# A change to a kernel

A Trainium2 kernel in raw Bass. Each change is traced through the code before it is run; then its result is given, and at the end why.

## The inputs

From the reference program:

~~~python
kernel_name = 'mk_prb_d1_jaxref_r8_3b51a7'
_drawn_inputs = setup_inputs
def setup_inputs(seed: int=0):
    np.random.seed(seed)
    _w = jnp.asarray
    def _L0_attn_setup():
        import jax, jax.numpy as jnp
        import numpy as np
        B, S, D, H = (2, 256, 256, 16)
        HD = D // H
        key = jax.random.key(seed)
        ks = jax.random.split(key, 5)
        scale = 0.02
        return {'hidden_states': jax.random.normal(ks[0], (B, S, D), dtype=jnp.float32), 'Wqkv_w': jax.random.normal(ks[1], (3 * D, D), dtype=jnp.float32) * scale, 'Wqkv_b': jax.random.normal(ks[2], (3 * D,), dtype=jnp.float32) * scale, 'out_w': jax.random.normal(ks[3], (D, D), dtype=jnp.float32) * scale, 'out_b': jax.random.normal(ks[4], (D,), dtype=jnp.float32) * scale}
    _L0_attn_in = _L0_attn_setup()
    def _L0_ffn_setup():
        import jax, jax.numpy as jnp
        import numpy as np
        CAP_FACTOR = 1.25
        MIN_CAPACITY = 4
        def _capacity(num_tokens, num_experts):
            cap = int(np.floor(CAP_FACTOR * num_tokens / num_experts))
            cap += cap % 2
            return max(cap, MIN_CAPACITY)
        key = jax.random.key(seed)
        k1, k2, k3, k4 = jax.random.split(key, 4)
        B, S, H, I, E = (4, 256, 256, 1024, 8)
        inputs = jax.random.normal(k1, (B, S, H), dtype=jnp.float32)
        gate_weight = jax.random.normal(k2, (E, H), dtype=jnp.float32) * np.sqrt(0.1 / H)
        wi = jax.random.normal(k3, (E, H, I), dtype=jnp.float32) * np.sqrt(0.1 / H)
        wo = jax.random.normal(k4, (E, I, H), dtype=jnp.float32) * np.sqrt(0.1 / I)
        return {'inputs': inputs, 'gate_weight': gate_weight, 'wi': wi, 'wo': wo}
    _L0_ffn_in = _L0_ffn_setup()
    _d = {'L0_attn_hidden_states': _L0_attn_in['hidden_states'], 'L0_attn_Wqkv_w': _L0_attn_in['Wqkv_w'], 'L0_attn_Wqkv_b': _L0_attn_in['Wqkv_b'], 'L0_attn_out_w': _L0_attn_in['out_w'], 'L0_attn_out_b': _L0_attn_in['out_b'], 'L0_ffn_gate_weight': _L0_ffn_in['gate_weight'], 'L0_ffn_wi': _L0_ffn_in['wi'], 'L0_ffn_wo': _L0_ffn_in['wo']}
    _x0 = _d['L0_attn_hidden_states']
    _d['L0_attn_hidden_states'] = jax.random.normal(jax.random.fold_in(jax.random.key(seed), 1), (4, 512, 256), dtype=_x0.dtype)
    del _x0
    return _d
def setup_inputs(seed=0):
    import zlib
    import numpy as np
    out = dict(_drawn_inputs(seed))
    spreads = {}
    factors = {'L0_attn_Wqkv_w': 8.0,
     'L0_attn_Wqkv_b': 7.451,
     'L0_attn_out_w': 5.837,
     'L0_attn_out_b': 12.34,
     'L0_ffn_gate_weight': 5.624,
     'L0_ffn_wi': 5.288,
     'L0_ffn_wo': 5.146}
    for name, (base, spread) in spreads.items():
        noise = np.random.default_rng([zlib.crc32(name.encode()), seed]).standard_normal(out[name].shape)
        drawn = base * np.exp(spread * noise) if base else spread * noise
        out[name] = jnp.asarray(drawn.astype(out[name].dtype))
    for name, factor in factors.items():
        out[name] = (out[name] * factor).astype(out[name].dtype)
    return out
~~~

## The kernel

This version passes the check below. Parts that the changes do not touch are left out, as marked.

~~~python
from contextlib import ExitStack
import concourse.bass as bass
from concourse import mybir
F32 = mybir.dt.float32
F32R = mybir.dt.float32r
BF16 = mybir.dt.bfloat16
I32 = mybir.dt.int32
ALU = mybir.AluOpType
ACT = mybir.ActivationFunctionType
AX_X = mybir.AxisListType.X
P = 128
HIGH, LOW = 0, 1
# ... lines 13 to 18 left out
def transformer_block(nc, x_in, wqkv_in, bqkv_in, wo_in, bo_in, gate_in, wi_in, wout_in, out):
    B, S, D = x_in.shape
    T = B * S
    NT = T // P
    TB = S // P
    KT = D // P
    H = 16
    HD = D // H
    E, _, FF = wi_in.shape
    CAP = int(1.25 * T / E)
    CAP += CAP % 2
    FT = FF // P
    HALF = FT // 2
    SLOTS = E * CAP
    EPS = 1e-5
    SCALE = float(HD) ** -0.5
    NTERM = len(Q_TERMS)
    MAX_ROW = NTERM * HD
    ROWS = MAX_ROW + 2
    HALF_ROWS = P // 2
    HG = 4
    HP = HG // 2
    BP = H // 2
    GROUPS = B * H // HG
    PAIRS = GROUPS // 2
    GPB = H // HG
    ROW_TILES = [(r, min(P, CAP - r)) for r in range(0, CAP, P)]
# ... lines 46 to 48 left out
    ROUTE_TILES = (NT // 2, NT)
# ... lines 50 to 58 left out
    STACK = BP * S
# ... lines 60 to 62 left out
    assert S == 4 * P and D == 2 * P and FT == 8 and len(ROW_TILES) == 3 and GPB == 4 and HG * HD * 2 == P
    ctx = ExitStack()
    with ctx:
# ... lines 66 to 71 left out
        def place(name, shape, dtype, at=None):
            size = 2 if dtype == BF16 else 4
            for n in shape[1:]:
                size *= n
            size = (size + 31) // 32 * 32
            offset = cursor[0] if at is None else at
            tensor = nc.alloc_sbuf_tensor_at(name, shape, dtype, offset=base + offset)
            if at is None:
                cursor[0] += size
                assert cursor[0] <= ARENA, (name, cursor[0])
            return tensor, offset + size
        def new(name, shape, dtype):
            return place(name, shape, dtype)[0]
        acc = new("acc", [P, NT, D], F32)
        xn = new("xn", [P, NT, D], F32)
        vg = new("vg", [P, NT, VG], F32)
        woT_h = new("woT_h", [P, KT, D], F32R)
        woT_l = new("woT_l", [P, KT, D], F32R)
        r_stack = cursor[0]
        stack = new("stack", [P, 2, 2, BP, S], F32R)
        xT_h, at = place("xT_h", [P, B, KT, S], F32R, r_stack)
        xT_l, at = place("xT_l", [P, B, KT, S], F32R, at)
        r_second = r_stack + 8 * STACK
        wi_h, at = place("wi_h", [P, KT, FF], F32R, r_second)
        wi_l, at = place("wi_l", [P, KT, FF], F32R, at)
        wo_h, at = place("wo_h", [P, FT, D], F32R, at)
        wo_l, at = place("wo_l", [P, FT, D], F32R, at)
        assert at == r_second + 8 * STACK
        r_probs = cursor[0]
        hidden, end = place("hidden", [P, FT, 2, CAP], F32R, r_probs)
        parts, at = place("parts", [P, RING, 2, S], F32R, r_probs)
        probs, cursor[0] = place("probs", [P, TB, HG, S], F32, r_probs)
        assert max(at, end) <= cursor[0]
        r_weights = cursor[0]
        wT_h = new("wT_h", [P, KT, 2 * D + VG], F32R)
        wT_l = new("wT_l", [P, KT, 2 * D + VG], F32R)
        w_rows = new("w_rows", [P, 3 * KT, D], F32)
        woT = place("woT", [P, KT, D], F32, r_weights + 2 * KT * (2 * D + VG) * 4)[0]
# ... lines 110 to 120 stand in the diff
        mpart, at = place("mpart", [P, 2, HG, 2, TB], F32R, at)
        rsum, at = place("rsum", [P, 2, S // 32], F32, at)
# ... lines 123 to 128 stand in the diff
        xd_even = new("xd_even", [P, 3, D], F32)
        xd = (xd_even, xd_odd)
        gate_rows = place("gate_rows", [E, D], F32, cursor[0])[0]
        xdT_h = new("xdT_h", [P, KT, CAP], F32R)
        xdT_l = new("xdT_l", [P, KT, CAP], F32R)
        wo_rows = new("wo_rows", [P, KT, D], F32)
        r_yT = cursor[0]
        yT = new("yT", [P, KT, CAP], F32)
        t_c, at = place("t_c", [P, NT, E], F32, r_yT)
        assert at <= cursor[0]
        r_rows = cursor[0]
        y_rows = new("y_rows", [P, 3, D], F32)
        bvb, at = place("bvb", [P, KT, P], F32, r_rows)
        assert at <= cursor[0]
        ident = new("ident", [P, P], F32)
        ones_r = new("ones_r", [2, S], F32)
        earlier = new("earlier", [P, P], BF16)
        onesb = new("onesb", [P, P], BF16)
        tiles_before = new("tiles_before", [P, NT * E], BF16)
        countsb = new("countsb", [P, P], BF16)
        m_i = place("m_i", [P, NT * E], I32, r_probs)[0]
        m_low = place("m_low", [P, NT * E], I32, r_probs + 4 * NT * E)[0]
        m_same = place("m_same", [P, NT * E], F32, r_probs + 8 * NT * E)[0]
        m_later = place("m_later", [P, NT * E], F32, r_probs + 12 * NT * E)[0]
        b_rows = new("b_rows", [3 * KT, P], F32)
        b_cols = new("b_cols", [P, 3 * KT], F32)
        bias = new("bias", [P, D], F32)
        stats = new("stats", [P, TB, 6], F32)
        mv = new("mv", [P, B, TB, 2], F32)
        vare = new("vare", [P, B, TB], F32)
        rstd = new("rstd", [P, B, TB], F32)
        descend = new("descend", [P, E], F32)
        starts = new("starts", [P, E], F32)
        onehb = new("onehb", [P, NT, E], BF16)
# ... lines 163 to 176 left out
        ps = ctx.enter_context(nc.psum_tensor("ps", [P, 8, 512], F32))
        parts_d = nc.dram_tensor("parts_scratch", [B, 2, 2, D, S], F32).ap()
# ... lines 179 to 200 left out
        s_h, s_gelu, s_gh, s_gl = sem("s_h"), sem("s_gelu"), sem("s_gh"), sem("s_gl")
# ... lines 202 to 206 left out
        s_vz, s_vslot = sem("s_vz"), sem("s_vslot")
        s_smax, s_red, s_mhi, s_msplit = sem("s_smax"), sem("s_red"), sem("s_mhi"), sem("s_msplit")
        s_mT, s_mev = sem("s_mT"), sem("s_mev")
        d_mrow = [sem("d_mrow0"), sem("d_mrow1")]
        s_st, s_exp, s_pv = sem("s_st"), sem("s_exp"), sem("s_pv")
        s_pt, s_rs, s_ctx = sem("s_pt"), sem("s_rs"), sem("s_ctx")
        s_cT, s_cTh, s_cTl, s_prj = sem("s_cT"), sem("s_cTh"), sem("s_cTl"), sem("s_prj")
        s_last_pt, s_last_rs = sem("s_last_pt"), sem("s_last_rs")
        s_last_ctx, s_last_cT = sem("s_last_ctx"), sem("s_last_cT")
        s_last_op, s_last_acc = sem("s_last_op"), sem("s_last_acc")
        s_woh, s_wol = sem("s_woh"), sem("s_wol")
# ... lines 218 to 230 left out
        MAXED = GROUPS - 2
        SCORES_AT = (0, 2, 4, 5, 7, 9, 11, 14)
        MAXIMA_AT = (1, 3, 6, 8, 10, 12, 13, 15)
        def place_of_scores(g, k):
            return 16 * g + SCORES_AT[k] if g < MAXED else 16 * MAXED + 8 * (g - MAXED) + k
        def place_of_max(g, c):
            return 16 * (g - 2) + MAXIMA_AT[c]
        def scored(at):
            if at >= 16 * MAXED:
                return True, 8 * MAXED + at - 16 * MAXED + 1
            g, r = divmod(at, 16)
# ... lines 242 to 250 left out
        def first_pair(g):
            return g % GPB // 2 * HG + g % 2
        def head_pair(g, pr, half, is_k, rows):
            lo = half * HALF_ROWS
            return stack[lo:lo + rows, g // GPB % 2, int(is_k), first_pair(g) + 2 * pr, :]
# ... lines 256 to 258 left out
        assert FIRST_OF[E] == 16
# ... lines 260 to 266 left out
        def load_rows(eng, e):
            rows = xd[e % 2]
# ... lines 269 to 272 left out
            eng.dma_start(rows[:, 0:2, :], xd_d[bass.ds(e * CAP, 2 * P), :].rearrange("(t p) d -> p t d", p=P)
                          ).then_inc(rows_sem(e), 16)
            eng.dma_start(rows[0:CAP - 2 * P, 2, :], xd_d[bass.ds(e * CAP + 2 * P, CAP - 2 * P), :]
# ... lines 276 to 280 left out
        def _(sp):
# ... lines 282 to 293 left out
            def store_rows(e):
                sp.wait_ge(s_yr, 2 * e + 2)
                sp.dma_start(yd_d[bass.ds(e * CAP, 2 * P), :].rearrange("(t p) d -> p t d", p=P), y_rows[:, 0:2, :]
                             ).then_inc(d_y, 16)
                sp.dma_start(yd_d[bass.ds(e * CAP + 2 * P, CAP - 2 * P), :], y_rows[0:CAP - 2 * P, 2, :]).then_inc(d_y, 16)
# ... lines 299 to 301 left out
            for n in range(N_QK):
                b, m = divmod(n, QK_TILES)
# ... lines 304 to 325 left out
            def load_max(g):
                sp.wait_ge(s_mev, g + 1)
                for pr in range(HP):
                    for half in range(2):
# ... lines 330 to 332 left out
                        sp.dma_start(dst.bitcast(F32), mrow[at:at + 2 * TB, g % 2, :].bitcast(F32)).then_inc(d_mrow[g % 2], 16)
            load_max(0)
            store_rows(E - 1)
            for g in range(1, GROUPS):
# ... lines 337 to 346 left out
        def _(pool):
# ... lines 348 to 358 left out
            for e in range(E):
                pool.memset(descend[:, e:e + 1], float(E - e)).then_inc(s_const, 1)
                pool.memset(starts[:, e:e + 1], float(e * CAP)).then_inc(s_const, 1)
# ... lines 362 to 365 left out
            pool.memset(xd_even[CAP - 2 * P:P, 2, :], 0.0).then_inc(s_pad, 1)
# ... lines 367 to 369 left out
            pool.dma_start(xd_d[0:SLOTS, :].rearrange("(p r) d -> p r d", r=per),
                           zeros[:, :].unsqueeze(1).to_broadcast([P, per, D])).then_inc(d_zero, 16)
# ... lines 372 to 392 left out
            pool.memset(xd_odd[CAP - 2 * P:P, 2, :], 0.0).then_inc(s_pad, 1)
# ... lines 394 to 396 left out
            def load_stack(p, sides=(0, 1)):
                b = p // 2
                for which in sides:
                    for r, part in enumerate((Q_TERMS, K_TERMS)[which]):
                        src = parts_d[b, which, part][p % 2 * P:(p % 2 + 1) * P, :].rearrange(
                            "(h m c) s -> h c m s", h=2, c=HD)
                        for half in range(2):
                            lo = half * HALF_ROWS
                            dst = stack[lo + r:lo + MAX_ROW:NTERM, b % 2, which, p % 2 * HG:(p % 2 + 1) * HG, :]
                            pool.dma_start(dst.bitcast(F32), src[half]).then_inc(d_stack[p % 4], 16)
            def load_ones(b):
                for half in range(2):
                    lo = half * HALF_ROWS + MAX_ROW
                    pool.dma_start(stack[lo:lo + 2, b % 2, 1, :, :].bitcast(F32), ones_r[:].unsqueeze(1).to_broadcast([2, BP, S])
                                   ).then_inc(d_ones[b % 2], 16)
            def expert(e):
                if e > 0:
                    split_low(3, e)
                if e < E - 1:
                    split_low(2, e + 1)
            def add_bias(b):
                pool.wait_ge(s_bias, 1)
                pool.wait_ge(s_comb, b + 1)
                tiles = slice(b * TB, (b + 1) * TB)
                pool.tensor_tensor(acc[:, tiles, :], acc[:, tiles, :], bias[:, :].unsqueeze(1).to_broadcast([P, TB, D]),
                                   ALU.add).then_inc(s_xb, 1)
            def split_max(g):
                u = g % 2
                pool.wait_ge(s_red, 8 * g + 8)
                if g > 1:
                    pool.wait_ge(s_mT, g - 1)
                maxima = negm[:, u, :].rearrange("p (j t) -> p j t", t=TB)
                pool.tensor_copy(mpart[:, u, :, 0, :], maxima).then_inc(s_mhi, 1)
                pool.wait_ge(s_mhi, g + 1)
                pool.tensor_tensor(mpart[:, u, :, 1, :], maxima, mpart[:, u, :, 0, :].bitcast(F32), ALU.subtract
                                   ).then_inc(s_msplit, 1)
            def copy_v(g):
                u = g % 2
                if g > 1:
                    pool.wait_ge(s_pv, TB * g - TB)
# ... lines 437 to 450 stand in the diff
            expert(0)
            for n in range(4):
                pool.wait_ge(d_parts[n], 16)
            split_output_weights()
            pool.memset(vslot[:], 0.0).then_inc(s_vz, 1)
            for e in range(1, E - 1):
                expert(e)
                if e in (1, 2):
                    load_stack(0, (e - 1,))
                if e == 2:
                    load_ones(0)
                if e in (4, 5):
                    load_stack(1, (e - 4,))
                if e == 2:
                    pool.memset(vslot[:, 0, :, :, HD:HD + 1], 1.0).then_inc(s_vz, 1)
                    pool.memset(vslot[:, 1, :, :, 0:1], 1.0).then_inc(s_vz, 1)
                if e == 5:
                    pool.wait_ge(s_vz, 3)
                    copy_v(0)
                    split_max(0)
            copy_v(1)
            expert(E - 1)
            def gather(b):
                for t in range(b * TB, (b + 1) * TB):
                    pool.indirect_dma_start(out=y_tok[:, t, :], out_offset=None, in_=yd_d,
                                            in_offset=bass.IndirectOffsetOnAxis(ap=from_slot[:, t:t + 1], axis=0)
                                            ).then_inc(d_gather[b], 16)
            def combine(b):
                tiles = slice(b * TB, (b + 1) * TB)
                pool.wait_ge(d_gather[b], 16 * TB)
                pool.tensor_tensor(y_tok[:, tiles, :], y_tok[:, tiles, :],
                                   weight[:, tiles].unsqueeze(2).to_broadcast([P, TB, D]), ALU.mult).then_inc(s_wy, 1)
                pool.wait_ge(s_wy, b + 1)
                pool.tensor_tensor(acc[:, tiles, :], acc[:, tiles, :], y_tok[:, tiles, :], ALU.add).then_inc(s_comb, 1)
            def accumulate(q, half):
                pool.wait_ge(s_prj, 2 * q + half + 1)
                pool.wait_ge(s_comb, q // 2 + 1)
                pool.wait_ge(s_xb, q // 2 + 1)
                if q % 2:
                    pool.wait_ge(s_acc, 2 * q - 1 + half)
                tiles = acc[:, q // 2 * TB + 2 * half:q // 2 * TB + 2 * half + 2, :]
                pool.tensor_tensor(tiles, prj[:, half, :].rearrange("p (i d) -> p i d", i=2), tiles, ALU.add
                                   ).then_inc(s_acc, 1)
            split_max(1)
            wait_used(pool, 3, E - 1)
            for n in range(4, RING):
                pool.wait_ge(d_parts[n], 16)
            load_stack(2)
            load_ones(1)
            for g in range(GROUPS):
                p, u = divmod(g, 2)
                if g == 1:
# ... lines 503 to 509 stand in the diff
                    gather(GATHER_AT.index(g))
                if u == 0 and 3 <= p + 2 < PAIRS:
                    if p > 1:
                        pool.wait_ge(s_exp, 16 * (p - 1))
# ... lines 514 to 521 stand in the diff
                if u == 1 and 1 <= p < PAIRS - 1:
                    accumulate(p - 1, 0)
                if u == 0 and p >= 2:
                    accumulate(p - 2, 1)
                if g + 2 < GROUPS:
                    split_max(g + 2)
                if 1 <= g < GROUPS - 1:
                    copy_v(g + 1)
        @block.scalar
        def _(act):
            act.dma_start(w_rows[:], wqkv_in.rearrange("(m p) d -> p m d", p=P)).then_inc(d_w, 16)
            act.dma_start(wo_rows[:], wo_in.rearrange("(m p) d -> p m d", p=P)).then_inc(d_w, 16)
            act.dma_start(gate_rows[:], gate_in).then_inc(d_w, 16)
            act.dma_start(b_rows[:], bqkv_in.rearrange("(m p) -> m p", p=P)).then_inc(d_w, 16)
            act.dma_start(bias[:], bo_in.rearrange("(a d) -> a d", a=1).to_broadcast([P, D])).then_inc(d_small, 16)
            def weight_banks():
                for kt in range(KT):
                    yield wT_h[:, kt, 512:512 + VG], ps[:, 4 + kt, 0:VG]
                for kt in range(KT):
                    yield wT_h[:, kt, 0:512], ps[:, 2 + kt, :]
                yield b_cols[:], ps[:, 7, 0:3 * KT]
            def root(b):
                act.wait_ge(s_var, b + 1)
                act.activation(vare[:, b, :], vare[:, b, :], ACT.Sqrt).then_inc(s_root, 1)
            act.wait_ge(s_warm, 1)
            def tokens_high(b):
                act.wait_ge(s_xT, b + 1)
                act.activation(xT_h[:, b, :, :], ps[:, XT_BANKS[b]:XT_BANKS[b] + 2, :], ACT.Copy).then_inc(s_xTh, 1)
            act.activation(warm[:], warm[:], ACT.Sqrt)
            root(0)
            for n, (dst, src) in enumerate(weight_banks()):
                act.wait_ge(s_wT, n + 1)
                act.activation(dst, src, ACT.Copy).then_inc(s_wTh, 1)
                if n == KT - 1:
                    tokens_high(0)
# ... lines 557 to 598 left out
            def first_rows_high():
                for kt in range(KT):
                    act.wait_ge(s_xdT0, kt + 1)
                    act.activation(xdT_h[:, kt, :], ps[:, row_bank(0) + kt, 0:CAP], ACT.Copy).then_inc(s_xdh0, 1)
            def rows_high(e):
# ... lines 604 to 606 left out
                act.activation(xdT_h[:], ps[:, row_bank(e):row_bank(e) + 2, 0:CAP], ACT.Copy).then_inc(s_xdh, 1)
# ... lines 608 to 612 left out
            def turn_max(g):
                act.wait_ge(s_mT, g + 1)
                act.activation(mrow[:, g % 2, :], ps[0:32, max_bank(g), 0:P], ACT.Copy).then_inc(s_mev, 1)
            def gelu(e, j):
                n = HALF * e + j
                pair = ps[:, HIDDEN_BANKS[j % 2]:HIDDEN_BANKS[j % 2] + 2, 0:CAP]
# ... lines 619 to 628 left out
            def expert(e):
# ... lines 630 to 638 left out
                else:
                    turn_max(0)
# ... lines 641 to 645 left out
                act.activation(yT[:], ps[:, 2:4, 0:CAP], ACT.Copy).then_inc(s_yT, 1)
            for e in range(E):
                expert(e)
            def take_context(q):
                act.wait_ge(s_cT, q + 1)
                if q > 0:
                    act.wait_ge(s_op, 2 * q)
                act.activation(ctxT_h[:], ctxT[:], ACT.Copy).then_inc(s_cTh, 1)
            def take_projected(q, half):
# ... lines 655 to 657 left out
                act.activation(prj[:, half, :], ps[:, 7, :], ACT.Copy).then_inc(s_prj, 1)
            def exponential(g, k):
                st, pr = divmod(k, HP)
                if pr == 0 and g > 0:
                    act.wait_ge(s_pv, TB * g + st + 1 - TB)
                act.wait_ge(s_st, 8 * g + k + 1)
                slot = place_of_scores(g, k) % 3
                act.activation(probs[:, st, HP * pr:HP * pr + HP, :], ps[:, 2 * slot:2 * slot + 2, :], ACT.Exp,
# ... lines 666 to 668 left out
            for g in range(GROUPS):
                p, u = divmod(g, 2)
                for k in range(8):
                    exponential(g, k)
                    if k == 2 and g + 1 < GROUPS:
                        turn_max(g + 1)
                    if k == 6 and u == 0 and p >= 1 and g < MAXED:
                        take_context(p - 1)
                if u == 1 and p >= 1 and g < MAXED:
                    take_projected(p - 1, 0)
                if u == 0 and p >= 2 and g < MAXED:
                    take_projected(p - 2, 1)
        @block.vector
        def _(dve):
# ... lines 683 to 696 left out
            def normalise_tokens(b):
                dve.wait_ge(s_root, b + 1)
                chain(ln, s_ln, dve.reciprocal(rstd[:, b, :], vare[:, b, :]))
                for t in range(TB):
                    last = dve.tensor_scalar(xn[:, b * TB + t, :], acc[:, b * TB + t, :], mv[:, b, t, 0:1],
                                             rstd[:, b, t:t + 1], ALU.subtract, ALU.mult)
# ... lines 703 to 715 left out
            dve.tensor_tensor(tiles_before[:], m_same[:], m_later[:], ALU.mult).then_inc(s_mask, 1)
# ... lines 717 to 732 left out
            def per_tile(column, tiles):
                return column[:, tiles].unsqueeze(2).to_broadcast([P, tiles.stop - tiles.start, E])
            def per_expert(row, n):
                return row[:, :].unsqueeze(1).to_broadcast([P, n, E])
            def newly(r):
                return slice(ROUTE_TILES[r - 1] if r else 0, ROUTE_TILES[r])
            def choose_experts(r):
# ... lines 740 to 746 left out
                chain(route, s_route, dve.scalar_tensor_tensor(out=c, in0=a, scalar=0.0, in1=per_expert(descend, n),
                                                               op0=ALU.is_equal, op1=ALU.mult))
                chain(route, s_route, dve.tensor_reduce(c_b[:, new], c, AX_X, ALU.max))
                dve.tensor_tensor(hot, c, per_tile(c_b, new), ALU.is_equal).then_inc(s_oneh, 1)
            def tile_counts(r):
                rows = ROUTE_TILES[r] * E
                dve.wait_ge(s_count, r + 1)
                dve.tensor_copy(countsb[0:rows, :], ps[0:rows, ROUTE_BANK, 256:256 + P]).then_inc(s_countb, 1)
            def slots(r):
# ... lines 756 to 758 left out
                chain(route, s_route, dve.tensor_tensor(c, onehb[:, new, :], per_expert(starts, n), ALU.mult))
# ... lines 760 to 762 left out
                chain(route, s_route, dve.tensor_tensor(c, ranks, onehb[:, new, :], ALU.mult))
# ... lines 764 to 766 left out
                chain(route, s_route, dve.scalar_tensor_tensor(out=d, in0=b, scalar=float(CAP), in1=d,
                                                               op0=ALU.is_lt, op1=ALU.mult))
# ... lines 769 to 773 left out
            def first_rows_low():
                for kt in range(KT):
                    dve.wait_ge(s_xdh0, kt + 1)
                    dve.tensor_tensor(xdT_l[:, kt, :], ps[:, row_bank(0) + kt, 0:CAP], xdT_h[:, kt, :].bitcast(F32), ALU.subtract
                                      ).then_inc(s_xdl0, 1)
            def rows_low(e):
                dve.wait_ge(s_xdh, e)
                dve.tensor_tensor(xdT_l[:], ps[:, row_bank(e):row_bank(e) + 2, 0:CAP], xdT_h[:].bitcast(F32), ALU.subtract
# ... lines 782 to 813 left out
            def reduce_max(g, c):
# ... lines 815 to 817 left out
                slot = 2 * (place_of_max(g, c) % 3) if g > 1 else FIRST_BANKS[c % 2]
                dve.tensor_reduce(negm[:, g % 2, c:HG * TB:8], ps[:, slot:slot + 2, :], AX_X, ALU.max,
                                  negate=True).then_inc(s_red, 1)
            def weights_of_tokens():
                chain(route, s_route, dve.tensor_scalar(keep[:], c_b[:], float(CAP), None, ALU.is_lt))
                dve.tensor_tensor(from_slot[:], c_c[:], keep[:], ALU.mult).then_inc(s_index, 1)
                dve.wait_ge(s_exp8, 1)
                chain(route, s_route, dve.tensor_reduce(c_a[:], t_b[:], AX_X, ALU.add))
                chain(route, s_route, dve.reciprocal(weight[:], c_a[:]))
                dve.tensor_tensor(weight[:], weight[:], keep[:], ALU.mult).then_inc(s_index, 1)
            def rows_back(e):
                dve.wait_ge(s_yb, e + 1)
                if after(e, 0):
                    dve.wait_ge(d_y, 32 * e)
                bank = back_bank(e)
                dve.tensor_copy(y_rows[:, 0:2, :], ps[:, bank, :].rearrange("p (t d) -> p t d", d=D)).then_inc(s_yr, 1)
                dve.tensor_copy(y_rows[0:CAP - 2 * P, 2, :], ps[0:CAP - 2 * P, bank + 1, 0:D]).then_inc(s_yr, 1)
            def expert(e):
                for j in range(HALF):
                    n = HALF * e + j
                    dve.wait_ge(s_gelu, n + 1)
                    dve.wait_ge(s_gh, n + 1)
                    tiles = slice(2 * j, 2 * j + 2)
                    dve.tensor_tensor(hidden[:, tiles, LOW, :], g32[:, j % 2, :, :], hidden[:, tiles, HIGH, :].bitcast(F32),
                                      ALU.subtract).then_inc(s_gl, 1)
                    if j == 0 and after(e, 0):
                        rows_back(e - 1)
                if before(e, E - 1):
                    rows_low(e + 1)
                    split_low(0, e + 1)
                    split_low(1, e + 1)
                for n in range(FIRST_OF[e], FIRST_OF[e + 1]):
                    reduce_max(*divmod(n, 8))
            for e in range(E):
# ... lines 852 to 867 stand in the diff
                dve.transpose(ctxT[:], ctx_sb[:].rearrange("p b c -> p (b c)")).then_inc(s_cT, 1)
            def take_projected(q, half):
                dve.wait_ge(s_op, 2 * q + half + 1)
                dve.wait_ge(s_acc, 2 * q - 1 + half)
                dve.tensor_copy(prj[:, half, :], ps[:, 7, :]).then_inc(s_prj, 1)
            def take_context(q):
                dve.wait_ge(s_cT, q + 1)
                dve.wait_ge(s_op, 2 * q)
                dve.tensor_copy(ctxT_h[:], ctxT[:]).then_inc(s_cTh, 1)
            for g in range(MAXED):
                for c in range(8):
                    reduce_max(g + 2, c)
                    if g == 0 and c == 0:
# ... lines 881 to 905 stand in the diff
                dve.transpose(ctxT[:, col], ctx_sb[:, blocks].rearrange("p b c -> p (b c)")).then_inc(s_last_cT, 1)
            for n, (first, end) in enumerate(LAST_PIECES):
                dve.wait_ge(s_last_op, n + 1)
                dve.wait_ge(s_acc, 2 * PAIRS - 4)
                tiles = acc[:, (B - 1) * TB + first:(B - 1) * TB + end, :]
                dve.tensor_tensor(tiles, ps[:, LAST_BANKS[first]:LAST_BANKS[end - 1] + 1, 0:D], tiles, ALU.add).then_inc(s_last_acc, 1)
        @block.tensor
        def _(pe):
            pe.wait_ge(s_const, 3)
            def keep_warm(products, bank):
                for _ in range(products):
                    pe.matmul(ps[:, bank, 0:P], onesb[:], onesb[:], start=True, stop=True)
            keep_warm(92, 0)
            def turn(dst, src, identity):
                return pe.transpose(dst, src, identity)
            def product(dst, w_parts, x_parts, first, last):
                (wh, wl), (xh, xl) = w_parts, x_parts
                pe.matmul(dst, wh, xh, start=first, stop=False)
                pe.matmul(dst, wl, xh, start=False, stop=False)
                return pe.matmul(dst, wh, xl, start=False, stop=last)
            def turn_tokens(b):
                pe.wait_ge(s_xn, b + 1)
                if b >= 2:
                    pe.wait_ge(s_xTl, 2 * b - 3)
                for kt in range(KT):
                    for t in range(TB):
                        last = turn(ps[:, XT_BANKS[b] + kt, t * P:(t + 1) * P], xn[:, b * TB + t, kt * P:(kt + 1) * P], ident[:])
                last.then_inc(s_xT, 1)
            pe.wait_ge(d_w, 16 * LOADS_W)
            for kt in range(KT):
                k = slice(kt * P, (kt + 1) * P)
                for m in range(2):
                    turn(ps[:, 4 + kt, m * P:(m + 1) * P], w_rows[:, 4 + m, k], ident[:])
                turn(ps[:, 4 + kt, 2 * P:2 * P + E], gate_rows[:, k], ident[0:E, 0:E]).then_inc(s_wT, 1)
            turn_tokens(0)
            for kt in range(KT):
                k = slice(kt * P, (kt + 1) * P)
# ... lines 943 to 953 left out
            def count(r):
                rows = ROUTE_TILES[r] * E
                pe.wait_ge(s_oneh, r + 1)
                pe.matmul(ps[0:rows, ROUTE_BANK, 256:256 + P], hot[:, 0:rows], onesb[:], start=True, stop=True
                          ).then_inc(s_count, 1)
            def rank(r):
                rows = ROUTE_TILES[r] * E
                pe.wait_ge(s_countb, r + 1)
                pe.wait_ge(s_mask, 5)
                new = slice(ROUTE_TILES[r - 1] * E if r else 0, rows)
                pe.matmul(ps[:, ROUTE_BANK, new], earlier[:], hot[:, new], start=True, stop=False)
                pe.matmul(ps[:, ROUTE_BANK, new], countsb[0:rows, :], tiles_before[0:rows, new],
                          start=False, stop=True).then_inc(s_rank, 1)
            def values(b, tiles):
                pe.wait_ge(s_xTl, b + 1)
                for i in tiles:
# ... lines 970 to 972 left out
                    for kt in range(KT):
                        col = slice(i * P, (i + 1) * P)
                        last = product(ps[:, 6 + t % 2, 0:VG], (xT_h[:, b, kt, col], xT_l[:, b, kt, col]),
                                       (wT_h[:, kt, 2 * D:], wT_l[:, kt, 2 * D:]), kt == 0, kt == KT - 1)
                    last.then_inc(s_v, 1)
            def queries_keys(n, steps=range(KT)):
                b, m = divmod(n, QK_TILES)
# ... lines 980 to 985 left out
                for kt in steps:
                    col = slice(m * P, (m + 1) * P)
                    last = product(ps[:, QK_BANKS[n % 3], :], (wT_h[:, kt, col], wT_l[:, kt, col]),
# ... lines 989 to 1047 left out
            def turn_max(g):
                pe.wait_ge(s_msplit, g + 1)
                turn(ps[0:2 * HG * TB, max_bank(g), 0:P], mpart[:, g % 2].rearrange("p j r t -> p (j r t)").bitcast(F32), ident[:]
                     ).then_inc(s_mT, 1)
            def row_maxima(g, c, bank):
                pr, t = divmod(c, TB)
# ... lines 1054 to 1057 left out
            def first_max(n, e):
# ... lines 1059 to 1067 left out
                else:
                    pe.wait_ge(s_mev, 1)
                row_maxima(*divmod(n, 8), FIRST_BANKS[n % 2])
            def turn_back(e):
# ... lines 1072 to 1076 left out
                for r, (at, rows) in enumerate(ROW_TILES):
                    for kt in range(KT):
                        to = r % 2 * D + kt * P
                        last = turn(ps[0:rows, back_bank(e) + r // 2, to:to + P], yT[:, kt, at:at + rows], ident[:])
                last.then_inc(s_yb, 1)
            def expert(e):
                max_at = FIRST_MAX.get(e, ())
                for i in range(FT):
# ... lines 1085 to 1096 left out
                    for kt in range(KT):
                        if i == 0 and e == 0:
                            pe.wait_ge(s_xdl0, kt + 1)
                        col = slice(i * P, (i + 1) * P)
                        last = product(ps[:, HIDDEN_BANKS[i // 2 % 2] + i % 2, 0:CAP], (wi_h[:, kt, col], wi_l[:, kt, col]),
# ... lines 1102 to 1108 left out
                else:
                    pe.wait_ge(s_yr, 2 * E - 2)
                    turn_max(0)
                if after(e, 0):
                    pe.wait_ge(s_yT, e)
                for i in range(FT):
# ... lines 1115 to 1118 left out
                    for m in range(KT):
                        col = slice(m * P, (m + 1) * P)
                        last = product(ps[:, 2 + m, 0:CAP], (wo_h[:, i, col], wo_l[:, i, col]),
# ... lines 1122 to 1135 left out
            pe.wait_ge(s_mev, 1)
# ... lines 1137 to 1143 left out
            def max_scores(g, c):
                if g >= GROUPS:
# ... lines 1146 to 1149 left out
            def scores(g, k):
                st, pr = divmod(k, HP)
                at = place_of_scores(g, k)
                free_slot(at)
                for half in range(2):
                    last = pe.matmul(ps[:, 2 * (at % 3) + half, :], head_pair(g, pr, half, True, ROWS)[:, st * P:(st + 1) * P],
                                     head_pair(g, pr, half, False, ROWS), start=True, stop=True)
                last.then_inc(s_st, 1)
            def weigh(g, st, half=None):
                u = g % 2
                pe.wait_ge(s_exp, 8 * g + HP * st + HP)
                if st == 0:
                    pe.wait_ge(s_vslot, g + 1)
                    if g > 0:
                        pe.wait_ge(s_pt, g)
                    else:
                        pe.wait_ge(s_yr, 2 * E)
                col = slice(0, S) if half is None else slice(half * S // 2, (half + 1) * S // 2)
                for pr in range(HP):
                    for side in range(2):
                        j = pr + 2 * side
                        last = pe.matmul(ps[32 * j:32 * j + 32, 6, col], vslot[:, u, st, j, :], probs[:, st, HP * pr + side, col],
                                         start=(st == 0), stop=(st == TB - 1 and half != 0))
                if half != 0:
                    last.then_inc(s_pv, 1)
            def weigh_last(st, half):
                u = (GROUPS - 1) % 2
                pe.wait_ge(s_exp, 8 * (GROUPS - 1) + HP * st + HP)
                if st == 0:
                    pe.wait_ge(s_vslot, GROUPS)
                    pe.wait_ge(s_pt, GROUPS - 1)
                    pe.wait_ge(s_prj, 2 * PAIRS - 4)
                col = slice(half * S // 2, (half + 1) * S // 2)
                for pr in range(HP):
                    for side in range(2):
                        j = pr + 2 * side
                        last = pe.matmul(ps[32 * j:32 * j + 32, 6 + half, col], vslot[:, u, st, j, :],
                                         probs[:, st, HP * pr + side, col], start=st == 0, stop=st == TB - 1)
                if half or st == TB - 1:
                    last.then_inc(s_pv, 1)
            def project(q, half, bank=7):
                for i in range(2):
                    col = slice((2 * half + i) * P, (2 * half + i + 1) * P)
                    last = product(ps[:, bank, i * D:(i + 1) * D], (ctxT_h[:, col], ctxT_l[:, col]),
                                   (woT_h[:, q % 2, :], woT_l[:, q % 2, :]), True, True)
                last.then_inc(s_op, 1)
            for g in range(MAXED):
                p, u = divmod(g, 2)
                if u == 0 and p + 1 < PAIRS:
# ... lines 1199 to 1203 left out
                pe.wait_ge(d_mrow[u], 64 * p + 64)
                scores(g, 0)
# ... lines 1206 to 1210 left out
                scores(g, 1)
                max_scores(g + 2, 1)
                scores(g, 2)
                if g > 0:
                    weigh(g - 1, TB - 1, 1)
                if g + 1 < GROUPS:
                    if u == 1 and p >= 2:
                        pe.wait_ge(s_prj, 2 * p - 2)
                    if u == 0 and p >= 2:
                        pe.wait_ge(s_prj, 2 * p - 3)
                    if g == 0:
                        pe.wait_ge(s_yr, 2 * E)
                    else:
                        pe.wait_ge(s_mev, g + 1)
                    turn_max(g + 1)
                scores(g, 3)
                max_scores(g + 2, 2)
                scores(g, 4)
                weigh(g, 0)
                max_scores(g + 2, 3)
                scores(g, 5)
                max_scores(g + 2, 4)
                weigh(g, 1)
                scores(g, 6)
                max_scores(g + 2, 5)
                if u == 1 and p >= 1:
                    pe.wait_ge(s_cTl, p)
                    pe.wait_ge(s_mev, g + 2)
                    project(p - 1, 0)
                if u == 0 and p >= 2:
                    pe.wait_ge(s_mev, g + 2)
                    project(p - 2, 1)
                max_scores(g + 2, 6)
                scores(g, 7)
# ... lines 1245 to 1264 stand in the diff
                        for half in range(2):
                            weigh_last(st, half)
            for half in range(2):
                weigh_last(TB - 1, half)
            def project_under_last():
                pe.wait_ge(s_cTl, PAIRS - 1)
                for t in range(TB):
                    col = slice(t * P, (t + 1) * P)
                    product(ps[:, LAST_BANKS[t], 0:D], (ctxT_h[:, col], ctxT_l[:, col]),
                            (woT_h[:, PAIRS % 2, :], woT_l[:, PAIRS % 2, :]), True, False)
            def project_last(n):
                pe.wait_ge(s_last_cT, n + 1)
                for t in range(*LAST_PIECES[n]):
                    last = pe.matmul(ps[:, LAST_BANKS[t], 0:D], ctxT[:, t * P:(t + 1) * P], woT[:, (PAIRS - 1) % 2, :],
                                     start=False, stop=True)
                last.then_inc(s_last_op, 1)
            pe.wait_ge(s_exp, 8 * GROUPS)
            project_under_last()
            for n in range(len(LAST_PIECES)):
                project_last(n)
_INS = ["L0_attn_hidden_states", "L0_attn_Wqkv_w", "L0_attn_Wqkv_b", "L0_attn_out_w", "L0_attn_out_b",
        "L0_ffn_gate_weight", "L0_ffn_wi", "L0_ffn_wo"]
def kernel(**inputs):
    import numpy as _np
    import concourse.bacc as _bacc
    from concourse import mybir as _mybir
    from concourse.bass_utils import run_bass_kernel_spmd as _run
    nc = _bacc.Bacc("TRN2", target_bir_lowering=False, num_devices=1)
    arrays, args = {}, []
    for name in _INS:
        a = _np.ascontiguousarray(inputs[name])
        arrays[f"in_{name}"] = a
        args.append(nc.dram_tensor(f"in_{name}", a.shape, _mybir.dt.from_np(a.dtype), kind="ExternalInput").ap())
    shape = arrays["in_" + _INS[0]].shape
# ... lines 1299 to 1302 left out
~~~

## The check

Each version is built for the chip and then run in the instruction-level simulator with its race detector on. The run must end, and the outputs must be finite and agree with the reference within bounds. A version can fail by a data race, a semaphore race, a deadlock, NaN or inf, wrong values, a read of memory that it has not written, or a refusal by the build. The simulator fills memory that was never written with NaN and refuses most reads of bytes that still belong to an earlier tile.

## Change 1, to the kernel above

~~~diff
--- before.py
+++ after.py
@@ -110,11 +110,11 @@
         xd_odd, at = place("xd_odd", [P, 3, D], F32, r_weights)
         g32, at = place("g32", [P, 2, 2, CAP], F32, at)
         assert at <= r_weights + 2 * KT * (2 * D + VG) * 4
-        turned, at = place("turned", [P, S // 32, 32], F32, r_weights)
+        TURNED = S + HD
+        turned, at = place("turned", [P, 2 * (TURNED + HD)], F32, r_weights)
         ctx_sb, at = place("ctx_sb", [P, S // 32, 32], F32, at)
-        ctxT, at = place("ctxT", [P, S], F32, at)
-        ctxT_h, at = place("ctxT_h", [P, S], F32R, at)
-        vslot, at = place("vslot", [P, 2, TB, HG, 32], F32, at)
+        assert at <= r_weights + 4 * (3 * D + 4 * CAP)
+        vslot, at = place("vslot", [P, 2, TB, HG, 32], F32, r_weights + 4 * (3 * D + 4 * CAP))
         assert at <= r_weights + 2 * KT * (2 * D + VG) * 4
         mrow, at = place("mrow", [32, 2, P], F32R, r_weights + 2 * KT * (2 * D + VG) * 4 + KT * D * 4)
         negm, at = place("negm", [P, 2, HG * TB], F32, at)
@@ -123,6 +123,14 @@
         assert at <= cursor[0]
         ctxT_l, at = place("ctxT_l", [P, S], F32R, cursor[0])
         prj, at = place("prj", [P, 2, S], F32, at)
+        ctxT, at = place("ctxT", [P, S], F32, at)
+        ctxT_h, at = place("ctxT_h", [P, S], F32R, at)
+        def turned_rows(u):
+            return turned[:, u * TURNED:u * TURNED + S]
+        def blocks_of(rows):
+            return rows.rearrange("p (b c) -> p b c", c=32)
+        sums_of_pair = turned[:, HD:HD + 2 * S].rearrange("p (u b c) -> p u b c", u=2, c=32)[:, :, :, 0]
+        values_of_pair = turned[:, :].rearrange("p (u x) -> p u x", u=2)[:, :, 0:S].rearrange("p u (b c) -> p u b c", c=32)[:, :, :, 0:HD]
         raw_wi = new("raw_wi", [P, KT, FF], F32)
         raw_wo = new("raw_wo", [P, FT, D], F32)
         zeros = place("zeros", [P, D], F32, cursor[0])[0]
@@ -437,14 +445,17 @@
                 b, c = divmod(g, GPB)
                 src = vg[:, b * TB:(b + 1) * TB, c // 2 * P:(c // 2 + 1) * P].rearrange("p t (j u c) -> p u t j c", u=2, c=HD)
                 pool.tensor_copy(vslot[:, u, :, :, u * HD:(u + 1) * HD], src[:, u]).then_inc(s_vslot, 1)
-            def normalise(g):
-                u = g % 2
-                pool.wait_ge(s_rs, g + 1)
-                if u == 0 and g > 1:
-                    pool.wait_ge(s_cT, g // 2)
-                cols = slice(u * HD, (u + 1) * HD)
-                pool.tensor_tensor(ctx_sb[:, :, cols], turned[:, :, cols], rsum[:, u].unsqueeze(2).to_broadcast([P, S // 32, HD]),
-                                   ALU.mult).then_inc(s_ctx, 1)
+            def normalise(q):
+                pool.wait_ge(s_rs, q + 1)
+                if q > 0:
+                    pool.wait_ge(s_cT, q)
+                pool.tensor_tensor(ctx_sb[:].rearrange("p b (u c) -> p u b c", u=2), values_of_pair,
+                                   rsum[:].unsqueeze(3).to_broadcast([P, 2, S // 32, HD]), ALU.mult).then_inc(s_ctx, 1)
+            def normalise_last():
+                pool.wait_ge(s_rs, PAIRS)
+                pool.wait_ge(s_cT, PAIRS - 1)
+                pool.tensor_tensor(ctx_sb[:, :, 0:HD], blocks_of(turned_rows(0))[:, :, 0:HD],
+                                   rsum[:, 0].unsqueeze(2).to_broadcast([P, S // 32, HD]), ALU.mult).then_inc(s_ctx, 1)
             def context_low(q):
                 pool.wait_ge(s_cTh, q + 1)
                 pool.tensor_tensor(ctxT_l[:], ctxT[:], ctxT_h[:].bitcast(F32), ALU.subtract).then_inc(s_cTl, 1)
@@ -503,7 +514,7 @@
                     pool.wait_ge(s_index, 4)
                     pool.wait_ge(d_y, 32 * E)
                 if u == 0 and g > 0:
-                    normalise(g - 1)
+                    normalise(p - 1)
                 if u == 1 and p >= 1:
                     context_low(p - 1)
                 if g in GATHER_AT:
@@ -514,8 +525,8 @@
                         for n in range(4 * ((p + 2) // 2 % 2), 4 * ((p + 2) // 2 % 2) + 4):
                             pool.wait_ge(d_parts[n], 32)
                     load_stack(p + 2)
-                if u == 1:
-                    normalise(g - 1)
+                if g == GROUPS - 1:
+                    normalise_last()
                 if g in COMBINE_AT:
                     combine(COMBINE_AT.index(g))
                     add_bias(COMBINE_AT.index(g))
@@ -852,16 +863,16 @@
                 expert(e)
             weights_of_tokens()
             def turn_out(g):
-                u = g % 2
+                q, u = divmod(g, 2)
                 dve.wait_ge(s_pv, TB * g + TB)
-                if g > 0:
-                    dve.wait_ge(s_ctx, g)
-                dve.transpose(turned[:].rearrange("p b c -> p (b c)"), ps[:, 6, :]).then_inc(s_pt, 1)
-                dve.wait_ge(s_pt, g + 1)
-                sums = turned[:, :, 0] if u else turned[:, :, HD]
-                dve.reciprocal(rsum[:, u], sums).then_inc(s_rs, 1)
+                if q > 0:
+                    dve.wait_ge(s_ctx, q)
+                dve.transpose(turned_rows(u), ps[:, 6, :]).then_inc(s_pt, 1)
+                if u == 1:
+                    dve.wait_ge(s_pt, g + 1)
+                    dve.reciprocal(rsum[:], sums_of_pair).then_inc(s_rs, 1)
             def turn_context(q):
-                dve.wait_ge(s_ctx, 2 * q + 2)
+                dve.wait_ge(s_ctx, q + 1)
                 if q > 0:
                     dve.wait_ge(s_cTh, q)
                     dve.wait_ge(s_cTl, q)
@@ -881,25 +892,28 @@
                         rows_back(E - 1)
                     if g > 0 and c == 1:
                         turn_out(g - 1)
-                    if g > 1 and g % 2 == 0 and c == 2:
+                    if g > 1 and g % 2 == 0 and c == 3:
                         turn_context(g // 2 - 1)
             turn_out(MAXED - 1)
             turn_context(PAIRS - 2)
             take_projected(PAIRS - 3, 1)
             take_context(PAIRS - 2)
             turn_out(MAXED)
-            dve.wait_ge(s_ctx, GROUPS - 1)
+            dve.wait_ge(s_pt, GROUPS - 1)
+            dve.reciprocal(rsum[:, 0], sums_of_pair[:, 0]).then_inc(s_rs, 1)
+            dve.wait_ge(s_ctx, PAIRS)
             dve.wait_ge(s_cTh, PAIRS - 1)
             dve.wait_ge(s_cTl, PAIRS - 1)
             for n, (first, end) in enumerate(LAST_PIECES):
                 col = slice(first * P, end * P)
                 blocks = slice(first * P // 32, end * P // 32)
                 dve.wait_ge(s_pv, TB * GROUPS + min(n, 1))
-                dve.transpose(turned[:, blocks].rearrange("p b c -> p (b c)"), ps[:, 7 if n else 6, col]).then_inc(s_last_pt, 1)
+                rows = turned_rows(1)[:, col]
+                dve.transpose(rows, ps[:, 7 if n else 6, col]).then_inc(s_last_pt, 1)
                 dve.wait_ge(s_last_pt, n + 1)
-                dve.reciprocal(rsum[:, 1, blocks], turned[:, blocks, 0]).then_inc(s_last_rs, 1)
+                dve.reciprocal(rsum[:, 1, blocks], blocks_of(rows)[:, :, 0]).then_inc(s_last_rs, 1)
                 dve.wait_ge(s_last_rs, n + 1)
-                dve.tensor_tensor(ctx_sb[:, blocks, HD:], turned[:, blocks, HD:],
+                dve.tensor_tensor(ctx_sb[:, blocks, HD:], blocks_of(rows)[:, :, HD:],
                                   rsum[:, 1, blocks].unsqueeze(2).to_broadcast([P, (end - first) * TB, HD]), ALU.mult
                                   ).then_inc(s_last_ctx, 1)
                 dve.wait_ge(s_last_ctx, n + 1)
@@ -1245,20 +1259,23 @@
                 max_scores(g + 2, 7)
                 weigh(g, 2)
             for g in (MAXED, GROUPS - 1):
-                pe.wait_ge(d_mrow[g % 2], 64 * (g // 2) + 64)
-                scores(g, 0)
+                if g == MAXED:
+                    pe.wait_ge(d_mrow[g % 2], 64 * (g // 2) + 64)
+                    scores(g, 0)
                 scores(g, 1)
                 weigh(g - 1, TB - 1)
-                if g == MAXED:
-                    pe.wait_ge(s_prj, 2 * PAIRS - 5)
-                    pe.wait_ge(s_mev, g + 1)
-                    turn_max(g + 1)
                 for st in range(TB - 1):
                     scores(g, 2 * st + 2)
                     scores(g, 2 * st + 3)
+                    if g == MAXED and st == 0:
+                        pe.wait_ge(s_prj, 2 * PAIRS - 5)
+                        pe.wait_ge(s_mev, g + 1)
+                        turn_max(g + 1)
                     if g == MAXED and st == TB - 2:
                         pe.wait_ge(s_mev, g + 2)
                         project(PAIRS - 3, 1)
+                        pe.wait_ge(d_mrow[(g + 1) % 2], 64 * ((g + 1) // 2) + 64)
+                        scores(g + 1, 0)
                     if g == MAXED:
                         weigh(g, st)
                     else:
~~~

### Trace

**Step 1. Hunks in order.**
- Allocations: `turned` becomes a flat [P, 1088], `ctx_sb` follows it, and `vslot` gets an explicit offset.
- `ctxT` and `ctxT_h` move behind `prj`, over `raw_wi`/`raw_wo`. New views: `turned_rows`, `blocks_of`, `sums_of_pair`, `values_of_pair`.
- Pool: `normalise` goes per pair and `normalise_last` is added; `s_rs`, `s_cT` and `s_ctx` are recounted.
- Pool loop: `normalise(p - 1)` at even g, `normalise_last()` at g = 15.
- DVE: `turn_out` takes one reciprocal per pair; `turn_context` waits `q + 1`.
- DVE loop and tail: `turn_context` moves to c == 3; the tail adds a reciprocal of `rsum[:, 0]` and uses `turned_rows(1)`.
- PE tail: `turn_max(15)` moves later, `scores(15, 0)` moves earlier.

**Step 2. Constants and bytes.** S = 512, D = 256, HD = 16, CAP = 320, TB = 4, GROUPS = 16, PAIRS = 8, MAXED = 14. TURNED = 528, so `turned` holds 2·544 = 1088 floats, 4352 bytes. `ctx_sb` adds 2048, giving 6400. The assert limit is 4·(768 + 1280) = 8192, which holds. `vslot` starts at 8192, the address it had before (four blocks of 2048 preceded it), and ends at 12288. The outer limit is 16·(512 + VG). `vg` slices reach column 256, so VG ≥ 256 and the limit is at least 12288.

**Step 3. Do the views name the right elements?** Group u = 0 sits at 0..511, group u = 1 at 528..1039. For u = 0 the values are columns 0..15 of each 32-block and the sum is column 16; for u = 1 the sum is column 0 and the values are columns 16..31, as the `vslot` memsets of 1.0 state.
- `sums_of_pair`: start 16, step 512 per u, 32 per b. u = 0 gives 16 + 32b; u = 1 gives 528 + 32b. Both are sum columns.
- `values_of_pair`: step 544 per u. u = 1 gives 544 + 32b + (0..15), which is 528 + 16 + 32b, the value columns. The last element is 544 + 480 + 15 = 1039, inside the written range.
- The gap 512..527 and the tail 1040..1087 are never written, but neither view touches them.

**Step 4. Operand legality.** The pair multiply has out [P, 2, 16, 16] with steps (16, 32, 1), in0 steps (544, 32, 1), in1 steps (16, 1, 0). That is three free dimensions. The Trainium skill's SBUF page describes an operand as a start address with step/count pairs in a 4-D layout, and its DVE operands page names tensor_tensor's layout as three 3-D patterns. The partition count is carried separately, so three free dimensions fit. All operands are SBUF, hence legal for Pool. The DVE reciprocal is [P, 2, 16] on both sides.

**Step 5. New aliases.** `turned` and `ctx_sb` now cover bytes 0..6400 over `xd_odd` (0..3072) and `g32` (3072..8192). Could `turn_out(0)` overwrite a live `g32`? The last `g32` reads feed `hidden`, then PE, `yT` and `s_yb`, which DVE waits for in `rows_back(E - 1)` at g = 0. `turn_out(0)` comes at g = 1. `xd_odd` is consumed by PE before that chain as well. Pool's first write to `ctx_sb` waits `s_rs`, which DVE raises later still.

`ctxT_l` occupies 0..2048 past the cursor, `prj` 2048..6144, `ctxT` 6144..8192, `ctxT_h` 8192..10240. `raw_wi` is 8192 bytes, so `ctxT_h` lies on the first quarter of `raw_wo`, newly. Its first write is ACT's `take_context(0)`, after `s_cT` 1, hence after DVE's `turn_context(0)` at g = 2. The splits of the last expert's weights feed PE's products for it, which `rows_back(E - 1)` follows. The split helpers themselves are in left-out lines; the printed chain orders their consumers.

**Step 6. Counts of `s_rs`, `s_ctx`, `s_cT`.** `turn_out(0..13)` raises `s_rs` seven times, at odd g. `turn_out(14)` has u = 0 and raises none; the tail reciprocal makes it 8. `normalise(0..6)` waits for 1..7, `normalise_last` for 8. `s_ctx` therefore reaches 7, then 8. `turn_context(q)` waits q + 1; the tail waits PAIRS = 8. `s_cT` is raised at g = 2, 4, .., 12 and once after the loop: 7, as `normalise_last` asks.

**Step 7. First trips.** DVE at g = 1 runs `turn_out(0)` with no `s_ctx` wait. At g = 2 `turn_out(1)` writes 528..1039, waits `s_pt` 2, and the reciprocal reads both halves. Pool at g = 2 runs `normalise(0)`. DVE at c == 3 runs `turn_context(0)` with `s_ctx` 1. At g = 3 `turn_out(2)` waits `s_ctx` 1, so rewriting half 0 follows the pair's read.

**Step 8. Does c == 3 or the later normalise close a cycle?** Middle trip g = 8: DVE `turn_out(7)` needs `s_pv` 32, from PE `weigh(7, 3, 1)`, issued after `scores(8, 2)` and before max 2 of group 10. Pool then needs `s_rs` 4. Its previous iteration ended with `split_max(9)` (DVE's g = 7 reductions, already done) and `copy_v(8)` (`s_pv` 28). `turn_context(3)` waits `s_ctx` 4 and `s_cTh`/`s_cTl` 3, set at pool g = 7. DVE reaches c == 3 after reducing max 3, which PE issues after `weigh(8, 0)`; that needs `s_pt` 8, given at c == 1. ACT's `take_context(3)` after k = 6 waits `s_cT` 4 and `s_op` 6, from `project(2, 1)`, issued before `scores(8, 7)`. Every edge points backward.

**Step 9. Hazards on `rsum` and `ctx_sb`.** A pair's reciprocal follows `s_ctx` ≥ q, so the earlier multiply has read `rsum`. `normalise(q)` waits `s_cT` q, so the transpose has read `ctx_sb`. In the tail, `rsum[:, 0]` is written after `turn_out(14)` waited `s_ctx` 7, and after `s_pt` 15 for the transpose. The pieces write `turned_rows(1)`, `rsum[:, 1]` and `ctx_sb` columns HD onward only after `s_ctx` 8, which implies `normalise(6)` and `s_cT` 7. `normalise_last` touches the other halves.

**Step 10. PE tail.** For g = 14: scores 0 and 1, `weigh(13, 3)`, scores 2 and 3, then `s_prj` 11, `s_mev` 15, `turn_max(15)`. ACT runs `turn_max(15)` after `exponential(14, 2)`. Do scores 2 and 3 need anything later from ACT? They sit at 226 and 227; with a ring of three, the prior users are 223 (a maximum) and 224 (`exponential(14, 0)`). No cycle there.

After scores 7: `s_mev` 16, `project(5, 1)`, `d_mrow[1]` ≥ 512, `scores(15, 0)` at 232, whose slot was 229, `exponential(14, 5)`. `load_max(15)` needs only `s_mev` 16 in its printed lines; lines 330 to 332 are not shown. `s_st` order is kept: `scores(15, 0)` is still number 121. The loop for g = 15 skips its own first score, so none is repeated.

**Step 11. Pool at the end.** g = 14: `normalise(6)`, then `accumulate(5, 1)` waits `s_prj` 12, which DVE gives after `turn_context(6)` and `project(5, 1)`; then `copy_v(15)`. g = 15: `context_low(6)` waits `s_cTh` 7 from DVE's `take_context(6)`, which precedes `turn_out(14)`; then `normalise_last` gets `s_rs` 8. DVE waits `s_ctx` 8 only after raising it.

**Step 12. Weighing.** No fault has been met in the printed lines. The riskiest new access is the pair read through `sums_of_pair` and `values_of_pair`, closed by `dve.wait_ge(s_pt, g + 1)` before the reciprocal and `dve.wait_ge(s_ctx, q)` before reuse. The remaining doubt is the unseen split code and other placements over `raw_wo`. The forecast is that the version passes.

Verdict before the run: it passes the check (chance of passing: 87 in 100).

### Result

The version passed the check. It also gave the right result on a Trainium2 chip.

## Why change 1 passed

A near version failed with a data race:

~~~text
RaceCondition: Single-core race (core 0)
WRITE(vslot_72) without proper synchronization with prior op READ(g32_69) which is DVE instruction #122, but this WRITE is only synchronized with DVE instructions through #120.
Prior Instruction I-1936 : DVE TensorTensor wait:S[s_gh]>=4 out=[dt.float32r@hidden_61_set+4160:[[5120, 128], [640, 2], [1, 320]]] in=[dt.float32@g32_69_set+640:[[1280, 128], [1, 640]], dt.float32@hidden_61_set+3840:[[5120, 128], [640, 2], [1, 320]]] op=AluOpType.subtract  update:S[s_gl]++1
Current Instruction I-475 :  PL Memset wait:S[s_wol]>=1 out=[dt.float32@vslot_72_set:[[1024, 128], [1, 1024]]] mode=Const constant=0  update:S[s_vz]++1
~~~

From that version to this one:

~~~diff
--- before.py
+++ after.py
@@ -114,5 +114,6 @@
         turned, at = place("turned", [P, 2 * (TURNED + HD)], F32, r_weights)
         ctx_sb, at = place("ctx_sb", [P, S // 32, 32], F32, at)
-        vslot, at = place("vslot", [P, 2, TB, HG, 32], F32, at)
+        assert at <= r_weights + 4 * (3 * D + 4 * CAP)
+        vslot, at = place("vslot", [P, 2, TB, HG, 32], F32, r_weights + 4 * (3 * D + 4 * CAP))
         assert at <= r_weights + 2 * KT * (2 * D + VG) * 4
         mrow, at = place("mrow", [32, 2, P], F32R, r_weights + 2 * KT * (2 * D + VG) * 4 + KT * D * 4)
~~~

The easiest place to break was `vslot`'s address. Pool clears it in `pool.memset(vslot[:], 0.0)`, placed before its loop over experts 1 to 6, while expert 0 may still use `g32`.

`g32` holds bytes 3072 to 8192 of `r_weights`. In the old layout four blocks of 2048 put `vslot` at 8192. This change moves `ctxT` and `ctxT_h` away, so `turned` (4352 bytes) and `ctx_sb` (2048) end at 6400. The near version placed `vslot` at that running `at`, so 6400 to 8192 lay over `g32`.

Its message names the pair. DVE #122 reads `g32` from element 640 (bytes 5632 to 8192) under `s_gh>=4`, which is expert 0, j = 3. I-475 clears `vslot`, ordered with DVE only through #120.

The explicit `r_weights + 4 * (3 * D + 4 * CAP)`, which is 8192, keeps the clear off `g32`. The rule, an overwrite must be ordered after the earlier read, comes from the message; the addresses come from the code. `turned` and `ctx_sb` may overlap `g32` because their first writes come after `rows_back(E - 1)`.

The trace in hindsight. Step 2 decided it: `vslot` "starts at 8192, the address it had before", and step 5 gives `g32` as 3072 to 8192. Neither step saw that the early memset makes that boundary matter, and step 12 ranked the pair views as riskiest instead.

Step 8 is false in "`s_cTh`/`s_cTl` 3, set at pool g = 7": Pool's `context_low(2)` sets only `s_cTl`; `s_cTh` 3 comes from ACT's `take_context(2)` at g = 6. The conclusion stands.

Step 5's weight splits and step 10's `load_max(15)` rested on left-out lines. The pass shows no race there in the simulator, and the chip run gave the right result.

To carry over. When buffers are moved out of an overlaid region, recompute the address of each later buffer and compare its earliest write, including an early memset, with the last read of whatever else lies on those bytes.
